# Dense node path: reflected y weights, bias carried by a scalar, half-width bias matmul

A Trainium2 kernel in raw Bass, reviewed for correctness before it was run.

## The reference

~~~python
import numpy as np
import jax
import jax.numpy as jnp
def _softmax(x, axis=-1):
    return jax.nn.softmax(x, axis=axis)
def _gelu(x):
    return jax.nn.gelu(x, approximate=True)
def _silu(x):
    return jax.nn.silu(x)
def _sigmoid(x):
    return jax.nn.sigmoid(x)
def _layernorm(x, axis=-1, eps=1e-05):
    m = jnp.mean(x, axis=axis, keepdims=True)
    v = jnp.var(x, axis=axis, keepdims=True)
    return (x - m) / jnp.sqrt(v + eps)
def _scatter_add(tgt, idx, src, axis=0):
    return tgt.at[idx].add(src)
def _segment_sum(src, seg, n):
    return jax.ops.segment_sum(src, seg, n)
kernel_name = 'mk_gnn_resnorm_d2_gnn_r64_06a3cc'
def setup_inputs(seed: int=0):
    np.random.seed(seed)
    _w = jnp.asarray
    def _rec_inputs():
        import jax
        import jax.numpy as jnp
        _gk = jax.random.key(seed)
        x = -0.0008691 + 1 * jax.random.normal(jax.random.fold_in(_gk, 1), (100000, 128), jnp.float32)
        src = jax.random.randint(jax.random.fold_in(_gk, 2), (25000,), 0, 100000, jnp.int32)
        dst = jnp.minimum((100000 * jax.random.uniform(jax.random.fold_in(_gk, 3), (25000,)) ** 2.0).astype(jnp.int32), 99999)
        _o = jnp.argsort(dst, stable=True)
        src = src[_o]
        dst = dst[_o]
        return (x, src, dst)
    x, src, dst = _rec_inputs()
    def _L0_gnn_setup():
        import jax, jax.numpy as jnp
        import numpy as np
        N_ATOMS = 10000
        N_EDGES = 10000
        IN_F = 128
        OUT_F = 128
        key = jax.random.key(seed)
        k1, k2, k3, k4, k5, k6 = jax.random.split(key, 6)
        atom_features = jax.random.normal(k1, (N_ATOMS, IN_F), dtype=jnp.float32)
        edge_indices = jax.random.randint(k2, (2, N_EDGES), 0, N_ATOMS, dtype=jnp.int64)
        bm_lim = 1.0 / np.sqrt(IN_F * 2)
        bu_lim = 1.0 / np.sqrt(IN_F + OUT_F)
        W_msg = jax.random.uniform(k3, (IN_F * 2, OUT_F), jnp.float32, -bm_lim, bm_lim)
        b_msg = jax.random.uniform(k4, (OUT_F,), jnp.float32, -bm_lim, bm_lim)
        W_upd = jax.random.uniform(k5, (IN_F + OUT_F, OUT_F), jnp.float32, -bu_lim, bu_lim)
        b_upd = jax.random.uniform(k6, (OUT_F,), jnp.float32, -bu_lim, bu_lim)
        return {'atom_features': atom_features, 'edge_indices': edge_indices, 'W_msg': W_msg, 'b_msg': b_msg, 'W_upd': W_upd, 'b_upd': b_upd}
    _L0_gnn_all = _L0_gnn_setup()
    _L0_gnn_in = {k: v for k, v in _L0_gnn_all.items() if k in ('W_msg', 'b_msg', 'W_upd', 'b_upd')}
    del _L0_gnn_all
    def _L1_gnn_setup():
        import jax, jax.numpy as jnp
        import numpy as np
        N = 50000
        E = 25000
        IN = 128
        OUT = 128
        H = 4
        HD = OUT // H
        key = jax.random.key(seed)
        k1, k2, k3, k4, k5 = jax.random.split(key, 5)
        x = jax.random.normal(k1, (N, IN), dtype=jnp.float32)
        edge_index = jax.random.randint(k2, (2, E), 0, N, dtype=jnp.int64)
        W = jax.random.normal(k3, (OUT, IN), dtype=jnp.float32) * (1.0 / np.sqrt(IN))
        att_src = jax.random.normal(k4, (1, H, HD), dtype=jnp.float32) * 0.1
        att_dst = jax.random.normal(k5, (1, H, HD), dtype=jnp.float32) * 0.1
        return {'x': x, 'edge_index': edge_index, 'W': W, 'att_src': att_src, 'att_dst': att_dst}
    _L1_gnn_all = _L1_gnn_setup()
    _L1_gnn_in = {k: v for k, v in _L1_gnn_all.items() if k in ('W', 'att_src', 'att_dst')}
    del _L1_gnn_all
    return {'x': x, 'src': src, 'dst': dst, 'L0_gnn_W_msg': _L0_gnn_in['W_msg'], 'L0_gnn_b_msg': _L0_gnn_in['b_msg'], 'L0_gnn_W_upd': _L0_gnn_in['W_upd'], 'L0_gnn_b_upd': _L0_gnn_in['b_upd'], 'L1_gnn_W': _L1_gnn_in['W'], 'L1_gnn_att_src': _L1_gnn_in['att_src'], 'L1_gnn_att_dst': _L1_gnn_in['att_dst']}
def reference(x, src, dst, L0_gnn_W_msg, L0_gnn_b_msg, L0_gnn_W_upd, L0_gnn_b_upd, L1_gnn_W, L1_gnn_att_src, L1_gnn_att_dst):
    import jax
    import jax.numpy as jnp
    def _L0_gnn_ref(atom_features, edge_indices, W_msg, b_msg, W_upd, b_upd):
        import jax, jax.numpy as jnp
        import numpy as np
        N_ATOMS = 10000
        N_EDGES = 10000
        IN_F = 128
        OUT_F = 128
        src, dst = (edge_indices[0], edge_indices[1])
        edge_in = jnp.concatenate([atom_features[src], atom_features[dst]], axis=-1)
        messages = edge_in @ W_msg + b_msg
        agg = jax.ops.segment_sum(messages, dst, num_segments=atom_features.shape[0])
        upd_in = jnp.concatenate([atom_features, agg], axis=-1)
        return upd_in @ W_upd + b_upd
    def _L1_gnn_ref(x, edge_index, W, att_src, att_dst):
        import jax, jax.numpy as jnp
        import numpy as np
        N = 50000
        E = 25000
        IN = 128
        OUT = 128
        H = 4
        HD = OUT // H
        n = x.shape[0]
        loops = jnp.arange(n, dtype=edge_index.dtype)
        ei = jnp.concatenate([edge_index, jnp.stack([loops, loops])], axis=1)
        src, dst = (ei[0], ei[1])
        h = (x @ W.T).reshape(n, H, HD)
        a_src = jnp.sum(h * att_src, axis=-1)
        a_dst = jnp.sum(h * att_dst, axis=-1)
        alpha = a_src[src] + a_dst[dst]
        alpha = jax.nn.leaky_relu(alpha, negative_slope=0.2)
        m = jax.ops.segment_max(alpha, dst, num_segments=n)
        e = jnp.exp(alpha - m[dst])
        s = jax.ops.segment_sum(e, dst, num_segments=n)
        e = e / s[dst]
        msg = h[src] * (e[:, :, None] + 1.0)
        out = jax.ops.segment_sum(msg, dst, num_segments=n)
        return out.reshape(n, -1)
    edge_index = jnp.stack([src, dst])
    x = _layernorm(x + _L0_gnn_ref(x, edge_index, L0_gnn_W_msg, L0_gnn_b_msg, L0_gnn_W_upd, L0_gnn_b_upd), axis=-1)
    x = _layernorm(x + _L1_gnn_ref(x, edge_index, L1_gnn_W, L1_gnn_att_src, L1_gnn_att_dst), axis=-1)
    return x
_drawn_inputs = setup_inputs
def setup_inputs(seed=0):
    import zlib
    import numpy as np
    out = dict(_drawn_inputs(seed))
    spreads = {}
    factors = {'L0_gnn_b_msg': 8.0, 'L1_gnn_att_dst': 4.43}
    for name, (base, spread) in spreads.items():
        noise = np.random.default_rng([zlib.crc32(name.encode()), seed]).standard_normal(out[name].shape)
        drawn = base * np.exp(spread * noise) if base else spread * noise
        out[name] = jnp.asarray(drawn.astype(out[name].dtype))
    for name, factor in factors.items():
        out[name] = (out[name] * factor).astype(out[name].dtype)
    return out
~~~

## The kernel before

This version passed the check below.

Parts that the change does not touch are left out, as marked.

~~~python
from contextlib import ExitStack
import numpy as np
import concourse.bass as bass
from concourse import mybir
F32, BF16, F16, I32 = mybir.dt.float32, mybir.dt.bfloat16, mybir.dt.float16, mybir.dt.int32
ALU = mybir.AluOpType
ACT = mybir.ActivationFunctionType
AX = mybir.AxisListType
P = 128
EPS = 1e-5
ROOT_EPS = EPS ** 0.5
SLOPE = 0.2
BIG = 1e30
TINY = 1e-30
ROUND = 1.5 * 2.0 ** 30
NO_ROW = 1e6
EARLY_FROM = ((0, 110), (28, 120))
LATE_N = 2688
SOFT_BACK1 = 2
SOFT_MAX = 10
SOFT_BACK2 = 15
SOFT_EXP = 18
SOFT_EXP2 = 20
SOFT_SUM = 21
SOFT_BACK3 = 27
SOFT_W = 30
def build(nc, x, src, dst, w_msg, b_msg, w_upd, b_upd, w_att, att_src, att_dst, out, y_rows, src_rows, node_rows, h_rows, src_cols,
          late_rows, late_idx):
    N, D = x.shape
    E = src.shape[0]
    H, HD = att_src.shape[1], att_src.shape[2]
    T = -(-E // P)
    ST = 4
    NV = T // ST
    J = 4
    GROUP = P * J
    FULL = N // GROUP
    TAIL = (N - FULL * GROUP) // J
    NG = FULL + 1
    C_MORE = range(2, NV, 5)
    B_LESS = range(3, NV - 4, 5)
# ... lines 42 to 44 left out
    D_DENSE = NG - D0
# ... lines 46 to 48 left out
    NU = T // 2
    A_LOOK, A_NU = 8, 40
    LP = P
    LT = LATE_N // LP
    LS = -(-LT // 4)
# ... lines 54 to 58 left out
    EDGES_LAST = E - (P - 1) * T
    HA, HB = D + H, D + 2 * H
    SENT = N
# ... lines 62 to 65 left out
    with ExitStack() as ctx:
        def sb(name, shape, dt=F32):
            return ctx.enter_context(nc.sbuf_tensor(name, shape, dt))
        def sem(name):
            return ctx.enter_context(nc.semaphore(name))
        def sems(name, n):
            return [sem(f"{name}{k}") for k in range(n)]
        bank = ctx.enter_context(nc.psum_tensor("bank", [P, 8, 512], F32))
# ... lines 74 to 109 left out
        diff16 = hA.rearrange("p h t -> p (h t)")[:, T:T + P // 2].bitcast(F16)
        src_b2 = hB.rearrange("p h t -> p (h t)")[:, 0:4 * P].rearrange("p (k c) -> p k c", k=2)
        ge = hB.rearrange("p h t -> p (h t)")[:, 4 * P:6 * P].bitcast(F16).rearrange("p (k c) -> p k c", k=2)
        carry4 = sb("carry4", [P, H])
        carry_row = sb("carry_row", [P, D])
        carry_deg = sb("carry_deg", [P, 1])
        carry_from = sb("carry_from", [P, P])
        back_from = sb("back_from", [P, P])
        ident = sb("ident", [P, P])
        ones_f = sb("ones_f", [P, P])
        ones_b = sb("ones_b", [P, P], BF16)
        w_yz = sb("w_yz", [P, 2 * D])
        w_m1 = sb("w_m1", [P, D])
        w_m2 = sb("w_m2", [P, D])
        w_ha = sb("w_ha", [P, D + 2 * H])
        w_h, w_a = w_ha[:, 0:D], w_ha[:, D:D + 2 * H]
        bias_yz, bias_y, bias_c = [sb(name, [P, 4 * D], BF16) for name in ("bias_yz", "bias_y", "bias_c")]
        x_in = sb("x_in", [P, 4, J * D])
        x_t = sb("x_t", [P, 2, J * D])
        out_st = sb("out_st", [P, 4, J * D])
        q_z = sb("q_z", [P, 2, 2])
        root_z = sb("root_z", [P, 2, 2])
        s_z = sb("s_z", [P, 2, 2])
        eps_col = sb("eps_col", [P, 4])
        junk = sb("junk", [P, D])
        squares = sb("squares", [P, 2, 2, 2 * D], BF16)
        squares_e = sb("squares_e", [P, ST, D], BF16)
        ring = sb("ring", [P, 4, ST * D])
        e_t = sb("e_t", [P, 2, ST * D])
        delta = sb("delta", [P, 2, ST * D])
        y_src = delta
# ... lines 141 to 162 left out
        head_mask, means = misc[:, 16:16 + H], misc[:, 32:36]
        part = y_e[:, 0, :]
        bias_f = part[:, 0:3 * D]
        rest = x1_t[:, :]
        bias_rest = rest[:, 0:3 * D]
        acc_b = node[:, 0, 0:3 * D]
        piece = node[:, 1, 0:2 * D].bitcast(BF16)[:, 0:3 * D]
        src_loaded, dst_loaded, w_loaded = sem("src_loaded"), sem("dst_loaded"), sem("w_loaded")
        att_loaded = sem("att_loaded")
        pool_const = sem("pool_const")
        keys_made, look_pe, look_ready, src_cols_saved = sem("keys_made"), sem("look_pe"), sem("look_ready"), sem("src_cols_saved")
        src_b_landed, ge_made, look_made, found = sems("src_b_landed", 4), sem("ge_made"), sem("look_made"), sem("found")
        code_made, q_made_rows = sem("code_made"), sem("q_made_rows")
        masks_made, masks_chain = sem("masks_made"), sem("masks_chain")
        setup_dve, setup_pe, weights_ready = sem("setup_dve"), sem("setup_pe"), sem("weights_ready")
        x_loaded, out_stored = sems("x_loaded", 4), sems("out_stored", 4)
        xt_made, xt_ready, yz_made = sem("xt_made"), sem("xt_ready"), sem("yz_made")
        stats_done, q_made, s_made, out_ready = sem("stats_done"), sem("q_made"), sem("s_made"), sem("out_ready")
        root_done, ms_made, root_o_done = sem("root_done"), sem("ms_made"), sem("root_o_done")
        src_landed, src_saved, scanned = sems("src_landed", 4), sems("src_saved", 2), sem("scanned")
        a1_made, at_ready, a2_made, ysrc_made = sem("a1_made"), sem("at_ready"), sem("a2_made"), sem("ysrc_made")
        carry_made, carry_ready, carry_done = sem("carry_made"), sem("carry_ready"), sem("carry_done")
        dst_landed = sems("dst_landed", 4)
        sums_made, e1_made, et_ready, e2_made = sem("sums_made"), sem("e1_made"), sem("et_ready"), sem("e2_made")
        delta_made, y_made, sq_done, r_made = sem("delta_made"), sem("y_made"), sem("sq_done"), sem("r_made")
        x1_made, e3_made, x1t_ready, e4_made = sem("x1_made"), sem("e3_made"), sem("x1t_ready"), sem("e4_made")
        a_kept = sem("a_kept")
# ... lines 190 to 211 left out
        XT_BANK, YZ_BANK = 0, 2
# ... lines 213 to 247 left out
        W_FROM, W_STEPS = 2, 16
# ... lines 249 to 270 left out
        def late_part(v):
            return [part for part in late_parts if part[0] <= v < part[1]][0]
        def late_of(table, part):
            v0, v1, early, first = part
            w = (v1 - v0) * ST
# ... lines 276 to 280 left out
        LAST_C = group(D0 - 1)
        block = ctx.enter_context(nc.Block())
        @block.sync
        def _(sp):
# ... lines 285 to 288 left out
            sp.dma_start(w_nat, w_att[:, :]).then_inc(w_loaded, 16)
            sp.dma_start(b_rows, b_upd.rearrange("(a d) -> a d", a=1).to_broadcast([P, D])).then_inc(w_loaded, 16)
            sp.dma_start(bm_row, b_msg.rearrange("(a d) -> a d", a=1).to_broadcast([P, D])).then_inc(w_loaded, 16)
            with nc.allow_non_contiguous_dma(reason="attention vectors as columns, 512 B each"):
                sp.dma_start(att_col[:, 0:1], att_src.rearrange("o h (c u) -> (o h c) u", u=1)).then_inc(att_loaded, 16)
# ... lines 294 to 315 left out
            def store_out(g):
                n, u, k = g
                sp.wait_ge(out_ready, 2 * n + 2)
                if isinstance(n, int) and n == NG - 1:
                    sp.dma_start(out_tail, out_st[0:TAIL, k, :]).then_inc(out_stored[k], 16)
# ... lines 321 to 342 left out
            def step_a(v, i, s, g, first):
                if v == 4:
# ... lines 345 to 347 left out
                    for part in late_parts:
                        v0, v1, early, first = part
                        sp.dma_start(late_of(late_idx, part), dst_inner[early:P, v0 * ST:v1 * ST]).then_inc(late_idx_saved, 16)
                dense(g)
                if 0 <= v - A_LOOK + 3 < A_NU:
# ... lines 353 to 420 left out
            def store_late(v):
                sp.wait_ge(fin_made, v + 1)
                part = late_part(v)
                sp.dma_start(step_cols(late_of(late_rows, part), v - part[0]),
                             rows[part[2]:P, v * ST:(v + 1) * ST, :].rearrange("p a d -> p (a d)")).then_inc(late_saved, 16)
            for v in range(3):
                load_d(v)
# ... lines 428 to 453 left out
        def _(pool):
# ... lines 455 to 503 left out
            for v in range(NV):
# ... lines 505 to 507 left out
                for j in range(ST):
                    t = v * ST + j
                    pool.indirect_dma_start(tile_of(ring, k, j), None, y_rows.rearrange("p (t d) -> (p t) d", d=D),
                                            bass.IndirectOffsetOnAxis(ap=q_i[:, t:t + 1], axis=0),
                                            bounds_check=last_edge, oob_is_err=False).then_inc(ds_landed[k], 16)
            pool.wait_ge(node_stored[0], 16 * (NV // 2 + 1))
            pool.wait_ge(node_stored[1], 16 * (NV // 2))
# ... lines 515 to 542 left out
            for k in range(LS):
                pool.wait_ge(late_loaded, 16 * LS)
                for i in range(4 * k, min(4 * k + 4, LT)):
                    pool.indirect_dma_start(out[:, :], bass.IndirectOffsetOnAxis(ap=late_i[0:LP, i:i + 1], axis=0),
                                            late_buf(k)[0:LP, (i % 4) * D:(i % 4 + 1) * D], None, bounds_check=last_node,
                                            oob_is_err=False).then_inc(late_scattered, 16)
            pool.wait_ge(first_fin, 1)
            pool.indirect_dma_start(out[:, :], bass.IndirectOffsetOnAxis(ap=first_write[:, :], axis=0), first_out, None,
                                    bounds_check=last_node, oob_is_err=False).then_inc(first_scattered, 16)
            pool.wait_ge(out_scattered, 16 * T)
            pool.wait_ge(late_scattered, 16 * LT)
            pool.wait_ge(first_scattered, 16)
        @block.tensor
        def _(pe):
# ... lines 557 to 576 left out
            def transpose_x(g):
                n, u, k = g
                parts = parts_of(g)
                pe.wait_ge(x_loaded[k], 16 * (u + 1))
                atleast(pe, xt_ready, n)
                for j in range(J):
                    mm = pe.transpose(bank[:, XT_BANK, j * P:j * P + parts], x_in[0:parts, k, j * D:(j + 1) * D],
                                      ident[0:parts, 0:parts])
                mm.then_inc(xt_made, 1)
            def make_yz(g):
                n, u, k = g
                parts = parts_of(g)
                pe.wait_ge(xt_ready, n + 1)
                for half in range(2):
                    atleast(pe, out_ready, 2 * n + half - 1)
                    b = YZ_BANK + half
                    pe.matmul(bank[0:parts, b, :], ones_b[:, 0:parts], bias_yz[:, :], start=True, stop=True)
                    for j in range(2):
                        r = (2 * half + j) * P
                        mm = pe.matmul(bank[0:parts, b, j * 256:j * 256 + 256], x_t[:, k % 2, r:r + parts], w_yz[:, :],
                                       start=False, stop=True, skip_group_check=True)
                    mm.then_inc(yz_made, 1)
            def transpose4(b, buf):
                for j in range(ST):
                    mm = pe.transpose(bank[:, b, j * P:(j + 1) * P], buf[:, j * D:(j + 1) * D], ident[:, :])
                return mm
            def a1(v, i, s):
                pe.wait_ge(src_landed[s % 4], 16 * ST * (i + 1 if s < 4 else i + 2))
                atleast(pe, at_ready, v)
                transpose4(1, ring[:, s % 4, :]).then_inc(a1_made, 1)
            def a2(v, s):
                pe.wait_ge(at_ready, v + 1)
                atleast(pe, ysrc_made, v)
                atleast(pe, scanned, v * ST)
                b = 4
                pe.matmul(bank[:, b, :], ones_b[:, :], bias_y[:, :], start=True, stop=True)
                pe.matmul(bank[:, b + 1, :], ones_b[:, :], bias_c[:, :], start=True, stop=True)
                for j in range(ST):
                    c = slice(j * P, (j + 1) * P)
                    pe.matmul(bank[:, b, c], e_t[:, s % 2, c], w_yz[:, 0:D], start=False, stop=True, skip_group_check=True)
                    mm = pe.matmul(bank[:, b + 1, c], e_t[:, s % 2, c], w_m1[:, :], start=False, stop=True,
                                   skip_group_check=True)
                mm.then_inc(a2_made, 1)
            def look_setup(v):
                if v == 2:
                    pe.wait_ge(keys_made, 1)
                    pe.transpose(bank[:, 6, 0:P], src_half[:, 0:P], ident[:, :])
                    pe.transpose(bank[0:T - P, 6, P:2 * P], src_half[:, P:T], ident[:, :]).then_inc(look_pe, 1)
                if v == 4:
                    pe.wait_ge(look_ready, 1)
                    pe.matmul(bank[:, 6, 0:2 * T], diff16, keys16, start=True, stop=True).then_inc(look_pe, 1)
            def look_bank(u):
                return (6 if u < A_NU else 4) + u % 2
            def look_up(u):
# ... lines 631 to 636 left out
                for a in range(2):
# ... lines 638 to 640 left out
                    mm = pe.matmul(bank[:, look_bank(u), c:c + T + 1], ge[:, u % 2, a * P:(a + 1) * P], look[:, 1, :],
                                   start=False, stop=True)
                mm.then_inc(look_made, 1)
            def step_a(v, i, s, g, first):
                transpose_x(g)
# ... lines 646 to 657 left out
                if isinstance(v, int) and v == 0:
                    pe.wait_ge(at_ready, NV)
                atleast(pe, et_ready, v)
                transpose4(1, ring[:, (s + 1) % 4, :]).then_inc(e1_made, 1)
            def e2(v, s):
                pe.wait_ge(et_ready, v + 1)
                atleast(pe, y_made, v)
                if v == 0:
                    pe.wait_ge(found, A_NU)
                pe.matmul(bank[:, 6, :], ones_b[:, :], bias_y[:, :], start=True, stop=True)
                for j in range(ST):
                    c = slice(j * P, (j + 1) * P)
                    pe.matmul(bank[:, 6, c], e_t[:, s % 2, c], w_yz[:, 0:D], start=False, stop=True, skip_group_check=True)
                    mm = pe.matmul(bank[:, 7, c], e_t[:, s % 2, c], w_m2[:, :], start=True, stop=True)
                mm.then_inc(e2_made, 1)
            def e3(v, k):
                pe.wait_ge(x1_made, v + 1)
                atleast(pe, a_kept, v)
                if v == 0:
                    pe.wait_ge(carry_done, 1)
                transpose4(4, node[:, k, :]).then_inc(e3_made, 1)
            def e4(v):
                pe.wait_ge(x1t_ready, v + 1)
                for j in range(ST):
                    mm = pe.matmul(bank[:, 4 + j // 2, (j % 2) * HB:(j % 2 + 1) * HB], x1_t[:, j * P:(j + 1) * P],
                                   w_ha[:, :], start=True, stop=True)
                mm.then_inc(e4_made, 1)
            def step_b(v, i, s, gs, first):
                for g in gs:
# ... lines 687 to 713 left out
            def c4(v, k):
# ... lines 715 to 718 left out
                for j in range(ST):
                    mm = pe.matmul(bank[:, 6 + j // 2, (j % 2) * HA:(j % 2 + 1) * HA], e_t[:, k, j * P:(j + 1) * P],
                                   w_ha[:, 0:HA], start=True, stop=True)
                mm.then_inc(c4_made, 1)
            def step_c(v, i, s, gs, first):
                g = gs[0]
# ... lines 725 to 752 left out
            def total_terms(v, s):
# ... lines 754 to 756 left out
                pe.matmul(bank[:, 4 + s, :], ident[:, :], rows[:, v * ST:(v + 1) * ST, :].rearrange("p a d -> p (a d)"),
                          start=False, stop=True).then_inc(total_made, 1)
            def step_d(v, i, s, g, done):
                if g is not None:
# ... lines 761 to 765 left out
                total_x1(v, s)
                total_terms(v, s)
            over_d_steps(step_d)
            pe.matmul(bank[:, 1, 0:D], carry_from[:, :], rows[:, T - 1, :], start=True, stop=False).then_inc(tail_carried, 1)
            pe.wait_ge(first_x1_landed, 16)
            pe.matmul(bank[:, 1, 0:D], ident[:, :], first_x1, start=False, stop=False)
            pe.wait_ge(first_self_made, 1)
            pe.matmul(bank[:, 1, 0:D], ident[:, :], first_self, start=False, stop=False)
            pe.wait_ge(first_sum_landed, 16)
            pe.matmul(bank[:, 1, 0:D], ident[:, :], first_sum, start=False, stop=True).then_inc(first_total, 1)
        @block.scalar
        def _(act):
            def mean_square(out1, in_, squares_to):
                return nc.scalar.activation(squares_to, in_, ACT.Square, scale=float(D) ** -0.5, accum_out=out1)
            def dense_stats(g):
                n, u, k = g
                parts = parts_of(g)
                for half in range(2):
                    act.wait_ge(yz_made, 2 * n + half + 1)
                    for j in range(2):
                        last = mean_square(q_z[0:parts, half, j:j + 1], bank[0:parts, YZ_BANK + half, j * 256:j * 256 + 256],
                                           squares[0:parts, half, j, :])
                    last.then_inc(stats_done, 1)
                    act.wait_ge(stats_done, 2 * n + half + 1)
                    atleast(act, s_made, 2 * n + half - 1)
                    nc.scalar.activation(root_z[0:parts, half, :], q_z[0:parts, half, :], ACT.Sqrt,
                                         bias=eps_col[0:parts, 1:2]).then_inc(root_done, 1)
            def keep_a1(v, k):
                act.wait_ge(a1_made, v + 1)
                atleast(act, a2_made, v - 1)
                nc.scalar.copy(e_t[:, k, :], bank[:, 1, :]).then_inc(at_ready, 1)
            def keep_ysrc(v, i, s):
                act.wait_ge(a2_made, v + 1)
                atleast(act, src_saved[s % 2], 16 * (fills(v) - 1))
# ... lines 800 to 808 left out
            def keep_e1(v, k):
# ... lines 810 to 812 left out
                atleast(act, e2_made, v - 1)
                nc.scalar.copy(e_t[:, k, :], bank[:, 1, :]).then_inc(et_ready, 1)
            def keep_e3(v):
                act.wait_ge(e3_made, v + 1)
                atleast(act, e4_made, v)
                nc.scalar.copy(x1_t[:, :], bank[:, 4, :]).then_inc(x1t_ready, 1)
            def edge_squares(v, rows_of, used, done):
# ... lines 820 to 823 left out
                act.wait_ge(ms_made, v + 1 if done is sq_done else v + 1 + NV)
                nc.scalar.activation(root_e[:, :], ms_e[:, :], ACT.Sqrt, bias=eps_col[:, 1:2]).then_inc(done, 1)
            def keep_h(v):
                act.wait_ge(e4_made, v + 1)
# ... lines 828 to 848 left out
            def keep_c3(v, k):
                act.wait_ge(c3_made, v + 1)
                atleast(act, c4_made, v - 1)
                nc.scalar.copy(e_t[:, k, :], bank[:, 1, :]).then_inc(yt_ready, 1)
            def step_c(v, i, s, gs, first):
                if not first:
# ... lines 855 to 868 left out
            def keep_xt_d(g):
                n, u, k = g
                parts = parts_of(g)
                act.wait_ge(xt_made, n + 1)
                act.wait_ge(yz_made, 2 * n - 2)
                src4 = bank[:, XT_BANK, :].rearrange("p (j r) -> p j r", j=J)[:, :, 0:parts]
                dst4 = x_t[:, k % 2, :].rearrange("p (j r) -> p j r", j=J)[:, :, 0:parts]
                nc.scalar.copy(dst4, src4).then_inc(xt_ready, 1)
            def root(b):
                k = halves_of(b)
                act.wait_ge(mv_made, b + 1)
                atleast(act, rstd_made, b)
                nc.scalar.activation(root_o[:, k, :], mv[:, k, :, 1], ACT.Sqrt, bias=eps_col[:, 0:1]).then_inc(root_o_done, 1)
            def finish(v):
                act.wait_ge(norm_ready, batch(v) + 1)
# ... lines 884 to 911 left out
            act.wait_ge(first_chain, 5)
            nc.scalar.activation(first_mv[:, 2:3], first_mv[:, 1:2], ACT.Sqrt, bias=eps_col[:, 0:1]).then_inc(first_root_done, 1)
            act.wait_ge(first_chain, 7)
            nc.scalar.activation(first_out, bank[:, 1, 0:D], ACT.Identity, bias=first_mv[:, 4:5], scale=first_mv[:, 3:4]
                                 ).then_inc(first_fin, 1)
        @block.vector
        def _(dve):
            v_ = nc.vector
            chain = {"setup": 0, "masks": 0, "soft": 0, "first": 0}
            def mask_step(ins):
                chain["masks"] += 1
                ins.then_inc(masks_chain, 1)
# ... lines 924 to 928 left out
            def make_masks():
# ... lines 930 to 955 left out
                v_.tensor_tensor(first_at[:, :], first_n[:, 0:1], first_base[:, :], ALU.add)
                mask_step(v_.tensor_scalar(first_n[:, 1:2], first_n[:, 1:2], float(-2 * N), float(2 * N), ALU.mult, ALU.add))
                v_.tensor_tensor(first_write[:, :], first_n[:, 1:2], dst_i[:, 0:1], ALU.add)
                v_.tensor_scalar(carry_from[:, :], ident[:, :], ends[:, 0:1], None, ALU.mult)
                v_.tensor_scalar(back_from[:, :], ident[:, :], ends[:, 1:2], None, ALU.mult)
                v_.tensor_tensor_scan(deg[:, :], same[:, :], ones_t, 0.0, ALU.mult, ALU.add).then_inc(masks_made, 1)
                dve.wait_ge(masks_made, 1)
            def make_weights():
                dve.wait_ge(pool_const, 8)
                dve.wait_ge(w_loaded, 7 * 16)
                mask_step(v_.tensor_tensor(u_x, u_x, ident[:, :], ALU.add))
                mask_step(centre(w_cx, u_x, 0))
                mask_step(centre(u_a, u_a, 1))
                mask_step(centre(b_rows, b_rows, 2))
                dve.wait_ge(att_loaded, 32)
                v_.tensor_scalar(att_blk[:, 0:H], head_mask, att_col[:, 0:1], None, ALU.mult)
                v_.tensor_scalar(att_blk[:, H:2 * H], head_mask, att_col[:, 1:2], None, ALU.mult).then_inc(setup_dve, 1)
                make_masks()
                dve.wait_ge(setup_pe, 3)
                for m in range(3):
                    v_.tensor_copy(tr[m], bank[:, 0, m * P:(m + 1) * P])
                v_.tensor_copy(bias_t, bank[:, 1, 0:2 * P])
                mask_step(v_.tensor_copy(w_h[:, :], bank[:, 0, 3 * P:4 * P]))
                mask_step(v_.scalar_tensor_tensor(w_zy, w_h[:, :], 2.0, ident[:, :], ALU.mult, ALU.add))
                centre(w_zy, w_zy, 3).then_inc(setup_dve, 1)
                dve.wait_ge(setup_dve, 2)
                v_.scalar_tensor_tensor(carry_from[:, :], bank[:, 1, 2 * P:3 * P], ends[:, 1:2], upper, ALU.is_equal, ALU.mult)
                mask_step(v_.tensor_scalar(means[:, 0:1], ends[:, 0:1], 1.0, None, ALU.mult))
                v_.tensor_scalar(tr[3], upper, -1.0, 1.0, ALU.mult, ALU.add)
                mask_step(v_.tensor_scalar(junk[:, :], ident[:, :], -1.0, None, ALU.mult))
                mask_step(v_.tensor_tensor(tr[3], tr[3], junk[:, :], ALU.add))
                v_.scalar_tensor_tensor(back_from[:, :], bank[:, 1, 3 * P:4 * P], ends[:, 0:1], tr[3], ALU.is_equal, ALU.mult
                                        ).then_inc(carry_ready, 1)
                dve.wait_ge(setup_pe, 4)
                v_.tensor_scalar(w_m1[:, :], bank[:, 2, 0:P], ROOT_EPS, None, ALU.mult)
                v_.tensor_scalar(w_m2[:, :], bank[:, 2, P:2 * P], ROOT_EPS, None, ALU.mult)
                v_.tensor_scalar(w_yz[:, 0:D], w_cx, ROOT_EPS, None, ALU.mult)
                v_.tensor_copy(w_yz[:, D:2 * D], bank[:, 3, 0:P])
                v_.tensor_copy(w_a[:, :], bank[:, 3, 2 * P:2 * P + 2 * H])
                v_.tensor_scalar(part[:, 0:D], b_rows, ROOT_EPS, None, ALU.mult)
                v_.tensor_copy(part[:, D:2 * D], bank[:, 3, P:2 * P])
                mask_step(v_.tensor_scalar(part[:, 2 * D:3 * D], bank[:, 2, 2 * P:3 * P], ROOT_EPS, None, ALU.mult))
                mask_step(v_.tensor_copy(piece, bias_f))
                mask_step(v_.tensor_scalar(acc_b, piece, ident[:, 0:1], None, ALU.mult))
                mask_step(v_.tensor_tensor(bias_rest, bias_f, piece, ALU.subtract))
                mask_step(v_.tensor_copy(piece, bias_rest))
                mask_step(v_.scalar_tensor_tensor(acc_b, piece, ident[:, 1:2], acc_b, ALU.mult, ALU.add))
                mask_step(v_.tensor_tensor(bias_f, bias_rest, piece, ALU.subtract))
                mask_step(v_.scalar_tensor_tensor(acc_b, bias_f, ident[:, 2:3], acc_b, ALU.mult, ALU.add))
                for bias, blocks in ((bias_yz, (0, 1)), (bias_y, (0, 0)), (bias_c, (2, 2))):
                    for c, m in enumerate(blocks):
                        last = v_.tensor_copy(bias[:, :].rearrange("p (a c) -> p a c", a=2)[:, :, c * D:(c + 1) * D],
                                              acc_b[:, m * D:(m + 1) * D].rearrange("p (u d) -> p u d", u=1
                                                                                    ).to_broadcast([P, 2, D]))
                last.then_inc(weights_ready, 1)
            def keep_xt(g):
                n, u, k = g
                parts = parts_of(g)
                dve.wait_ge(xt_made, n + 1)
                atleast(dve, yz_made, 2 * n - 2)
                src4 = bank[:, XT_BANK, :].rearrange("p (j r) -> p j r", j=J)[:, :, 0:parts]
                dst4 = x_t[:, k % 2, :].rearrange("p (j r) -> p j r", j=J)[:, :, 0:parts]
                v_.tensor_copy(dst4, src4).then_inc(xt_ready, 1)
            def finish_dense(g):
                for half in range(2):
                    finish_half(g, half)
            def finish_half(g, half):
                n, u, k = g
                parts = parts_of(g)
                m = 2 * n + half + 1
                if half == 0:
                    atleast(dve, out_stored[k], 16 * u)
                dve.wait_ge(root_done, m)
                v_.reciprocal(s_z[0:parts, half, :], root_z[0:parts, half, :]).then_inc(s_made, 1)
                dve.wait_ge(s_made, m)
                z2 = bank[0:parts, YZ_BANK + half, :].rearrange("p (j c) -> p j c", j=2)[:, :, D:2 * D]
                s2 = s_z[0:parts, half, :].rearrange("p (j u) -> p j u", u=1).to_broadcast([parts, 2, D])
                o2 = out_st[0:parts, k, half * 2 * D:(half + 1) * 2 * D].rearrange("p (j d) -> p j d", j=2)
                v_.tensor_tensor(o2, z2, s2, ALU.mult).then_inc(out_ready, 1)
            def scan_tile(v, s, j):
                t = v * ST + j
                got = bank[:, 5, j * D:(j + 1) * D]
                if isinstance(t, int) and t == 0:
                    v_.tensor_copy(rows[:, 0, :], got).then_inc(scanned, 1)
                    return
                dve.wait_ge(scanned, t)
                v_.scalar_tensor_tensor(rows[:, bass.ds(t, 1), :].rearrange("p a d -> p (a d)"),
                                        rows[:, bass.ds(t - 1, 1), :].rearrange("p a d -> p (a d)"),
                                        same[:, bass.ds(t, 1)], got, ALU.mult, ALU.add).then_inc(scanned, 1)
            def make_keys(v):
                if v == 1:
                    mask_step(v_.tensor_scalar(key_hi, key_h, ROUND, None, ALU.add))
                    mask_step(v_.tensor_scalar(key_hi, key_hi, ROUND, None, ALU.subtract))
                    mask_step(v_.tensor_tensor(key_lo, key_h, key_hi, ALU.subtract))
                    v_.tensor_copy(keys16[:, 0:T], key_hi)
                    v_.tensor_copy(keys16[:, T:2 * T], key_lo)
                    mask_step(v_.tensor_copy(diff16, ident[:, :]))
                    v_.tensor_tensor(diff16[:, 1:P], ident[:, 1:P], ident[:, 0:P - 1], ALU.subtract).then_inc(keys_made, 1)
                if v == 3:
                    dve.wait_ge(look_pe, 1)
# ... lines 1056 to 1138 left out
            def make_x1(v, k, stored):
                dve.wait_ge(sq_done, v + 1)
                v_.reciprocal(r_e[:, :], root_e[:, :]).then_inc(r_made, 1)
                dve.wait_ge(r_made, v + 1)
                atleast(dve, node_stored[k], stored)
# ... lines 1144 to 1190 left out
            def spread_terms():
                dve.wait_ge(a_kept, NV)
                soft(v_.tensor_tensor(heads(hA), node_a[:, H:2 * H, :], bc(is_last), ALU.mult))
                soft(back_scan(hA, None), wait=False)
                assert chain["soft"] == SOFT_BACK1
                dve.wait_ge(soft_dve, chain["soft"])
# ... lines 1197 to 1206 left out
            def make_r2(v):
                dve.wait_ge(sq2_done, v + 1)
                atleast(dve, h2_made, v)
                v_.reciprocal(r_e[:, :], root_e[:, :]).then_inc(r2_made, 1)
            def keep_h2(v, k):
                dve.wait_ge(r2_made, v + 1)
# ... lines 1213 to 1231 left out
            def alpha_max(v):
                now = bass.ds(v * ST, ST)
                dve.wait_ge(alpha_made, 3 * v + 2)
                v_.tensor_tensor(hE[:, :, now], hE[:, :, now], hD[:, :, now], ALU.max).then_inc(alpha_made, 1)
            def end_of_four(u):
                if u % 4 == 3 or u == NU - 1:
# ... lines 1238 to 1282 left out
            for h in range(H):
                last = v_.tensor_scalar(rest[:, h * P:(h + 1) * P], ident[:, :], hB[:, h, T - 1:T], None, ALU.mult)
            soft(last, wait=False)
            assert chain["soft"] == SOFT_MAX
            v_.tensor_scalar(junk[:, :], back_from[:, :], BIG, -BIG, ALU.mult, ALU.add).then_inc(masks_chain, 1)
            chain["masks"] += 1
            dve.wait_ge(masks_chain, chain["masks"])
# ... lines 1290 to 1297 left out
            soft(v_.tensor_tensor(heads(hA), heads(hE), bc(is_last), ALU.mult))
            soft(back_scan(hA, None), wait=False)
            assert chain["soft"] == SOFT_BACK2
            dve.wait_ge(soft_dve, chain["soft"])
            dve.wait_ge(soft_pe, 3)
            soft(v_.tensor_copy(carry4[:, :], bank[:, 4, 0:H]))
            soft(add_carry(hA, in_tail))
            soft(v_.tensor_tensor(heads(hB), heads(hD), heads(hA), ALU.subtract), wait=False)
            assert chain["soft"] == SOFT_EXP
            soft(v_.tensor_tensor(heads(hC), heads(hC), heads(hA), ALU.subtract))
            soft(v_.tensor_scalar(heads(hC), heads(hC), 0.0, None, ALU.min), wait=False)
            assert chain["soft"] == SOFT_EXP2
            dve.wait_ge(soft_act, 1)
            for h in range(H):
                last = v_.tensor_tensor_scan(hA[:, h, :], same[:, :], hB[:, h, :], 0.0, ALU.mult, ALU.add)
            soft(last, wait=False)
            assert chain["soft"] == SOFT_SUM
            dve.wait_ge(soft_dve, chain["soft"])
# ... lines 1316 to 1321 left out
            soft(v_.tensor_tensor(heads(hA), heads(hD), bc(is_last), ALU.mult))
            soft(back_scan(hA, None), wait=False)
            assert chain["soft"] == SOFT_BACK3
            dve.wait_ge(soft_dve, chain["soft"])
# ... lines 1326 to 1352 left out
            def edge_sum(v, j):
                t = v * ST + j
                dve.wait_ge(weighted, v + 1)
                if isinstance(t, int) and t == 0:
                    v_.tensor_copy(junk[:, 0:1], ident[:, 0:1]).then_inc(summed, 1)
                    return
                dve.wait_ge(summed, t)
# ... lines 1360 to 1375 left out
            def moments_of(b):
# ... lines 1377 to 1379 left out
                v_.tensor_tensor(cv_sum[:, k, :], bn6[:, k, :, 2], bn6[:, k, :, 5], ALU.add)
                v_.tensor_tensor(m_diff[:, k, :], bn6[:, k, :, 1], bn6[:, k, :, 4], ALU.subtract).then_inc(diff_made, 1)
                dve.wait_ge(diff_made, b + 1)
                v_.scalar_tensor_tensor(m_sq[:, k, :], m_diff[:, k, :], 0.25, m_diff[:, k, :], ALU.mult, ALU.mult
# ... lines 1384 to 1387 left out
            def scales(b):
                k = halves_of(b)
                dve.wait_ge(root_o_done, b + 1)
                atleast(dve, fin_made, steps_of(b)[0])
                v_.reciprocal(rstd[:, k, :], root_o[:, k, :]).then_inc(rstd_made, 1)
                dve.wait_ge(rstd_made, b + 1)
                v_.scalar_tensor_tensor(shift[:, k, :], mv[:, k, :, 0], -0.5, rstd[:, k, :], ALU.mult, ALU.mult
# ... lines 1395 to 1443 left out
            first_step(v_.scalar_tensor_tensor(first_mv[:, 1:2], first_mv[:, 1:2], 1.0 / D, first_mv[:, 5:6], ALU.mult, ALU.add),
                       wait=False)
            dve.wait_ge(first_root_done, 1)
            first_step(v_.reciprocal(first_mv[:, 3:4], first_mv[:, 2:3]))
            first_step(v_.scalar_tensor_tensor(first_mv[:, 4:5], first_mv[:, 0:1], -0.5, first_mv[:, 3:4], ALU.mult, ALU.mult),
                       wait=False)
_INS = ["x", "src", "dst", "L0_gnn_W_msg", "L0_gnn_b_msg", "L0_gnn_W_upd", "L0_gnn_b_upd", "L1_gnn_W", "L1_gnn_att_src",
        "L1_gnn_att_dst"]
def kernel(**inputs):
# ... lines 1453 to 1456 left out
    for name in _INS:
        a = np.ascontiguousarray(inputs[name])
        arrays[f"in_{name}"] = a
        args.append(nc.dram_tensor(f"in_{name}", a.shape, mybir.dt.from_np(a.dtype), kind="ExternalInput").ap())
    n, d = inputs["x"].shape
    tiles = -(-inputs["src"].shape[0] // P)
    out = nc.dram_tensor("out", (n, d), F32, kind="ExternalOutput").ap()
    y_rows = nc.dram_tensor("y_rows", (P, tiles * d), F32, kind="Internal").ap()
    src_rows = nc.dram_tensor("src_rows", (P, tiles * d), F32, kind="Internal").ap()
    node_rows = nc.dram_tensor("node_rows", (P, tiles * d), F32, kind="Internal").ap()
    h_rows = nc.dram_tensor("h_rows", (P, tiles * d), F32, kind="Internal").ap()
    src_cols = nc.dram_tensor("src_cols", (tiles, P), F32, kind="Internal").ap()
    late_rows = nc.dram_tensor("late_rows", (LATE_N, d), F32, kind="Internal").ap()
    late_idx = nc.dram_tensor("late_idx", (LATE_N, 1), I32, kind="Internal").ap()
# ... lines 1471 to 1474 left out
~~~

## The change

In the dense path the y columns feed only a sum of squares, so any orthogonal map of them is free. The change builds a Householder reflection that sends the scaled y bias to a constant vector `beta`. It folds the reflection into `w_yz[:, 0:D]` and lets the Square activation add the constant through its bias operand. The bias matmul then covers only the 256 z columns of each bank instead of all 512. The z bias is stored less `beta`, and the final multiply restores it with one `scalar_tensor_tensor`. The edge path keeps the unreflected weights in a new `w_y`.

~~~diff
--- before.py
+++ after.py
@@ -118,13 +118,16 @@
         ident = sb("ident", [P, P])
         ones_f = sb("ones_f", [P, P])
         ones_b = sb("ones_b", [P, P], BF16)
         w_yz = sb("w_yz", [P, 2 * D])
+        w_y = sb("w_y", [P, D])
+        beta, beta_q, mirror = sb("beta", [P, 1]), sb("beta_q", [P, 1]), sb("mirror", [P, 4])
         w_m1 = sb("w_m1", [P, D])
         w_m2 = sb("w_m2", [P, D])
         w_ha = sb("w_ha", [P, D + 2 * H])
         w_h, w_a = w_ha[:, 0:D], w_ha[:, D:D + 2 * H]
-        bias_yz, bias_y, bias_c = [sb(name, [P, 4 * D], BF16) for name in ("bias_yz", "bias_y", "bias_c")]
+        bias_z = sb("bias_z", [P, 2 * D], BF16)
+        bias_y, bias_c = [sb(name, [P, 4 * D], BF16) for name in ("bias_y", "bias_c")]
         x_in = sb("x_in", [P, 4, J * D])
         x_t = sb("x_t", [P, 2, J * D])
         out_st = sb("out_st", [P, 4, J * D])
         q_z = sb("q_z", [P, 2, 2])
@@ -173,8 +176,9 @@
         keys_made, look_pe, look_ready, src_cols_saved = sem("keys_made"), sem("look_pe"), sem("look_ready"), sem("src_cols_saved")
         src_b_landed, ge_made, look_made, found = sems("src_b_landed", 4), sem("ge_made"), sem("look_made"), sem("found")
         code_made, q_made_rows = sem("code_made"), sem("q_made_rows")
         masks_made, masks_chain = sem("masks_made"), sem("masks_chain")
+        norm_b_made, beta_made = sem("norm_b_made"), sem("beta_made")
         setup_dve, setup_pe, weights_ready = sem("setup_dve"), sem("setup_pe"), sem("weights_ready")
         x_loaded, out_stored = sems("x_loaded", 4), sems("out_stored", 4)
         xt_made, xt_ready, yz_made = sem("xt_made"), sem("xt_ready"), sem("yz_made")
         stats_done, q_made, s_made, out_ready = sem("stats_done"), sem("q_made"), sem("s_made"), sem("out_ready")
@@ -589,14 +593,14 @@
                 pe.wait_ge(xt_ready, n + 1)
                 for half in range(2):
                     atleast(pe, out_ready, 2 * n + half - 1)
                     b = YZ_BANK + half
-                    pe.matmul(bank[0:parts, b, :], ones_b[:, 0:parts], bias_yz[:, :], start=True, stop=True)
                     for j in range(2):
                         r = (2 * half + j) * P
-                        mm = pe.matmul(bank[0:parts, b, j * 256:j * 256 + 256], x_t[:, k % 2, r:r + parts], w_yz[:, :],
-                                       start=False, stop=True, skip_group_check=True)
-                    mm.then_inc(yz_made, 1)
+                        pe.matmul(bank[0:parts, b, j * 256:j * 256 + 256], x_t[:, k % 2, r:r + parts], w_yz[:, :],
+                                  start=j == 0, stop=True, skip_group_check=True)
+                    pe.matmul(bank[0:parts, b, :].rearrange("p (j c) -> p j c", j=2)[:, :, D:2 * D], ones_b[:, 0:parts],
+                              bias_z[:, :], start=False, stop=True, skip_group_check=True).then_inc(yz_made, 1)
             def transpose4(b, buf):
                 for j in range(ST):
                     mm = pe.transpose(bank[:, b, j * P:(j + 1) * P], buf[:, j * D:(j + 1) * D], ident[:, :])
                 return mm
@@ -612,9 +616,9 @@
                 pe.matmul(bank[:, b, :], ones_b[:, :], bias_y[:, :], start=True, stop=True)
                 pe.matmul(bank[:, b + 1, :], ones_b[:, :], bias_c[:, :], start=True, stop=True)
                 for j in range(ST):
                     c = slice(j * P, (j + 1) * P)
-                    pe.matmul(bank[:, b, c], e_t[:, s % 2, c], w_yz[:, 0:D], start=False, stop=True, skip_group_check=True)
+                    pe.matmul(bank[:, b, c], e_t[:, s % 2, c], w_y[:, :], start=False, stop=True, skip_group_check=True)
                     mm = pe.matmul(bank[:, b + 1, c], e_t[:, s % 2, c], w_m1[:, :], start=False, stop=True,
                                    skip_group_check=True)
                 mm.then_inc(a2_made, 1)
             def look_setup(v):
@@ -666,9 +670,9 @@
                     pe.wait_ge(found, A_NU)
                 pe.matmul(bank[:, 6, :], ones_b[:, :], bias_y[:, :], start=True, stop=True)
                 for j in range(ST):
                     c = slice(j * P, (j + 1) * P)
-                    pe.matmul(bank[:, 6, c], e_t[:, s % 2, c], w_yz[:, 0:D], start=False, stop=True, skip_group_check=True)
+                    pe.matmul(bank[:, 6, c], e_t[:, s % 2, c], w_y[:, :], start=False, stop=True, skip_group_check=True)
                     mm = pe.matmul(bank[:, 7, c], e_t[:, s % 2, c], w_m2[:, :], start=True, stop=True)
                 mm.then_inc(e2_made, 1)
             def e3(v, k):
                 pe.wait_ge(x1_made, v + 1)
@@ -774,18 +778,20 @@
             pe.wait_ge(first_sum_landed, 16)
             pe.matmul(bank[:, 1, 0:D], ident[:, :], first_sum, start=False, stop=True).then_inc(first_total, 1)
         @block.scalar
         def _(act):
-            def mean_square(out1, in_, squares_to):
-                return nc.scalar.activation(squares_to, in_, ACT.Square, scale=float(D) ** -0.5, accum_out=out1)
+            act.wait_ge(norm_b_made, 1)
+            nc.scalar.activation(beta[:, :], mirror[:, 0:1], ACT.Sqrt, scale=1.0 / D).then_inc(beta_made, 1)
+            def mean_square(out1, in_, squares_to, bias=0.0):
+                return nc.scalar.activation(squares_to, in_, ACT.Square, scale=float(D) ** -0.5, bias=bias, accum_out=out1)
             def dense_stats(g):
                 n, u, k = g
                 parts = parts_of(g)
                 for half in range(2):
                     act.wait_ge(yz_made, 2 * n + half + 1)
                     for j in range(2):
                         last = mean_square(q_z[0:parts, half, j:j + 1], bank[0:parts, YZ_BANK + half, j * 256:j * 256 + 256],
-                                           squares[0:parts, half, j, :])
+                                           squares[0:parts, half, j, :], beta_q[0:parts, :])
                     last.then_inc(stats_done, 1)
                     act.wait_ge(stats_done, 2 * n + half + 1)
                     atleast(act, s_made, 2 * n + half - 1)
                     nc.scalar.activation(root_z[0:parts, half, :], q_z[0:parts, half, :], ACT.Sqrt,
@@ -969,8 +975,10 @@
                 mask_step(centre(b_rows, b_rows, 2))
                 dve.wait_ge(att_loaded, 32)
                 v_.tensor_scalar(att_blk[:, 0:H], head_mask, att_col[:, 0:1], None, ALU.mult)
                 v_.tensor_scalar(att_blk[:, H:2 * H], head_mask, att_col[:, 1:2], None, ALU.mult).then_inc(setup_dve, 1)
+                v_.scalar_tensor_tensor(junk[:, :], b_rows, ROOT_EPS * ROOT_EPS, b_rows, ALU.mult, ALU.mult,
+                                        accum_out=mirror[:, 0:1]).then_inc(norm_b_made, 1)
                 make_masks()
                 dve.wait_ge(setup_pe, 3)
                 for m in range(3):
                     v_.tensor_copy(tr[m], bank[:, 0, m * P:(m + 1) * P])
@@ -978,8 +986,20 @@
                 mask_step(v_.tensor_copy(w_h[:, :], bank[:, 0, 3 * P:4 * P]))
                 mask_step(v_.scalar_tensor_tensor(w_zy, w_h[:, :], 2.0, ident[:, :], ALU.mult, ALU.add))
                 centre(w_zy, w_zy, 3).then_inc(setup_dve, 1)
                 dve.wait_ge(setup_dve, 2)
+                dve.wait_ge(beta_made, 1)
+                v_.tensor_scalar(w_y[:, :], w_cx, ROOT_EPS, None, ALU.mult)
+                v_.tensor_scalar(beta_q[:, :], beta[:, :], float(D) ** -0.5, None, ALU.mult)
+                mask_step(v_.tensor_scalar(part[:, 0:D], b_rows, ROOT_EPS, beta[:, 0:1], ALU.mult, ALU.subtract))
+                v_.scalar_tensor_tensor(part[:, D:2 * D], w_y[:, :], 1.0, part[:, 0:D], ALU.mult, ALU.mult,
+                                        accum_out=mirror[:, 1:2])
+                mask_step(v_.scalar_tensor_tensor(part[:, 2 * D:3 * D], part[:, 0:D], 1.0, part[:, 0:D], ALU.mult, ALU.mult,
+                                                  accum_out=mirror[:, 2:3]))
+                mask_step(v_.tensor_scalar(mirror[:, 2:3], mirror[:, 2:3], TINY, -0.5, ALU.max, ALU.mult))
+                mask_step(v_.reciprocal(mirror[:, 3:4], mirror[:, 2:3]))
+                mask_step(v_.tensor_tensor(mirror[:, 1:2], mirror[:, 1:2], mirror[:, 3:4], ALU.mult))
+                mask_step(v_.scalar_tensor_tensor(w_yz[:, 0:D], part[:, 0:D], mirror[:, 1:2], w_y[:, :], ALU.mult, ALU.add))
                 v_.scalar_tensor_tensor(carry_from[:, :], bank[:, 1, 2 * P:3 * P], ends[:, 1:2], upper, ALU.is_equal, ALU.mult)
                 mask_step(v_.tensor_scalar(means[:, 0:1], ends[:, 0:1], 1.0, None, ALU.mult))
                 v_.tensor_scalar(tr[3], upper, -1.0, 1.0, ALU.mult, ALU.add)
                 mask_step(v_.tensor_scalar(junk[:, :], ident[:, :], -1.0, None, ALU.mult))
@@ -988,26 +1008,24 @@
                                         ).then_inc(carry_ready, 1)
                 dve.wait_ge(setup_pe, 4)
                 v_.tensor_scalar(w_m1[:, :], bank[:, 2, 0:P], ROOT_EPS, None, ALU.mult)
                 v_.tensor_scalar(w_m2[:, :], bank[:, 2, P:2 * P], ROOT_EPS, None, ALU.mult)
-                v_.tensor_scalar(w_yz[:, 0:D], w_cx, ROOT_EPS, None, ALU.mult)
                 v_.tensor_copy(w_yz[:, D:2 * D], bank[:, 3, 0:P])
                 v_.tensor_copy(w_a[:, :], bank[:, 3, 2 * P:2 * P + 2 * H])
                 v_.tensor_scalar(part[:, 0:D], b_rows, ROOT_EPS, None, ALU.mult)
-                v_.tensor_copy(part[:, D:2 * D], bank[:, 3, P:2 * P])
+                v_.tensor_scalar(part[:, D:2 * D], bank[:, 3, P:2 * P], beta[:, 0:1], None, ALU.subtract)
                 mask_step(v_.tensor_scalar(part[:, 2 * D:3 * D], bank[:, 2, 2 * P:3 * P], ROOT_EPS, None, ALU.mult))
                 mask_step(v_.tensor_copy(piece, bias_f))
                 mask_step(v_.tensor_scalar(acc_b, piece, ident[:, 0:1], None, ALU.mult))
                 mask_step(v_.tensor_tensor(bias_rest, bias_f, piece, ALU.subtract))
                 mask_step(v_.tensor_copy(piece, bias_rest))
                 mask_step(v_.scalar_tensor_tensor(acc_b, piece, ident[:, 1:2], acc_b, ALU.mult, ALU.add))
                 mask_step(v_.tensor_tensor(bias_f, bias_rest, piece, ALU.subtract))
                 mask_step(v_.scalar_tensor_tensor(acc_b, bias_f, ident[:, 2:3], acc_b, ALU.mult, ALU.add))
-                for bias, blocks in ((bias_yz, (0, 1)), (bias_y, (0, 0)), (bias_c, (2, 2))):
-                    for c, m in enumerate(blocks):
-                        last = v_.tensor_copy(bias[:, :].rearrange("p (a c) -> p a c", a=2)[:, :, c * D:(c + 1) * D],
-                                              acc_b[:, m * D:(m + 1) * D].rearrange("p (u d) -> p u d", u=1
-                                                                                    ).to_broadcast([P, 2, D]))
+                for bias, m, times in ((bias_z, 1, 2), (bias_y, 0, 4), (bias_c, 2, 4)):
+                    last = v_.tensor_copy(bias[:, :].rearrange("p (a c) -> p a c", a=times),
+                                          acc_b[:, m * D:(m + 1) * D].rearrange("p (u d) -> p u d", u=1
+                                                                                ).to_broadcast([P, times, D]))
                 last.then_inc(weights_ready, 1)
             def keep_xt(g):
                 n, u, k = g
                 parts = parts_of(g)
@@ -1030,9 +1048,9 @@
                 dve.wait_ge(s_made, m)
                 z2 = bank[0:parts, YZ_BANK + half, :].rearrange("p (j c) -> p j c", j=2)[:, :, D:2 * D]
                 s2 = s_z[0:parts, half, :].rearrange("p (j u) -> p j u", u=1).to_broadcast([parts, 2, D])
                 o2 = out_st[0:parts, k, half * 2 * D:(half + 1) * 2 * D].rearrange("p (j d) -> p j d", j=2)
-                v_.tensor_tensor(o2, z2, s2, ALU.mult).then_inc(out_ready, 1)
+                v_.scalar_tensor_tensor(o2, z2, beta[0:parts, :], s2, ALU.add, ALU.mult).then_inc(out_ready, 1)
             def scan_tile(v, s, j):
                 t = v * ST + j
                 got = bank[:, 5, j * D:(j + 1) * D]
                 if isinstance(t, int) and t == 0:
~~~

## The check

The check is the build for the chip, then a run in the instruction-level simulator with its race detector on. The run must end, and the outputs must be finite and agree with the reference within bounds. The ways it can end:

A. it passes
B. a data race: two accesses to the same memory (SBUF, PSUM or DRAM) that nothing orders, a PSUM bank conflict among them
C. a semaphore race: a wait that different increments can meet, or an increment or clear that is not ordered with a wait and can change what the wait sees
D. deadlock or hang: instructions wait on each other for ever, whether the build finds the cycle, the simulator stops, or the run times out
E. NaN or inf turns up in an output or on the way
F. wrong values: finite, but they differ from the reference by more than the check allows
G. a read of memory that was never written or still holds another tile's data, or an access out of bounds
H. the build refuses the kernel: no space, an operand or instruction that the hardware rules do not allow, or a check of the builder such as low-precision accumulation
I. the chip stops the program with an error

## The review, before the run

**Algebra.** With b = `ROOT_EPS * b_rows`, `mirror[:, 0]` is |b|² and `beta` is |b|/sqrt(D). The vector v = b − beta gives w_yz = w_y + v·(w_y·v)·(−2/v·v), a reflection that takes b to beta·1. Square computes D^-0.5·(in + beta). The y columns lack exactly beta, and the z columns were biased by b_z − beta, so both come out right. `finish_half` computes (z + beta)·s. An inexact ACT Sqrt cancels in z and touches only a term weighted by eps. Because b is centred, v·v is about 2|b|², near 1e-6. The `TINY` guard is idle and nothing overflows.

**PSUM written bits.** This place needs the most care.
- The j=0 matmul has `start=j == 0`. By the Trainium skill's PSUM page, that clears the bits of the whole 2 KiB bank on the quadrants written.
- The j=1 matmul, without start, finds columns 256–511 clear and overwrites them.
- The bias matmul then finds bits set on 128–255 and 384–511 and adds.
- A start on both j would have lost the first z block's bits; the code avoids this.
- The tail group (40 partitions) uses the same partition range in all three matmuls.

**yz_made.** There is still one increment per half, now on the last of the three matmuls, so `2 * n + half + 1` holds. Bank reuse is still guarded by `atleast(pe, out_ready, 2 * n + half - 1)`.

**New semaphores.** ACT now begins with `act.wait_ge(norm_b_made, 1)`.
- DVE reaches that increment after `pool_const`, `w_loaded` and `att_loaded`. The visible loads are issued on SP, and no ACT instruction precedes the wait.
- DVE then waits `beta_made`, which ACT posts straight away. There is no cycle, and each semaphore is incremented once.

**Cross-engine ordering.**
- `mirror[:, 0:1]`: DVE to ACT by `norm_b_made`. DVE later writes only columns 1–3.
- `beta`: ACT to DVE by `beta_made`.
- `beta_q`: written by DVE before `weights_ready`. ACT reads it after `yz_made`, whose producer needs those weights, so the order is transitive.
- `w_y` and `w_yz` are complete before `weights_ready`.

**DVE chain.** Each dependent read follows a `mask_step`. The unguarded writes (`w_y`, `beta_q`, `mirror[:, 1:2]` and `part[:, D:2 * D]` among them) precede a guarded instruction in the same queue. The old code already used this pattern for `tr[3]` and `junk`. `part` is rewritten only after the guarded `w_yz` write has finished reading it.

**Earlier use of `part`.** It is now written before `setup_pe` reaches 4. It aliases `y_e[:, 0, :]`. If another setup operand of PE's fourth group lived there, this would be a race. The visible aliases use `x1_t` and `node`, and `b_rows` and `w_cx` must be distinct because they are read beside it. The remaining aliases are in omitted lines.

**Shapes.**
- `bias_z` is [P, 256] against an output of [parts, 2, 128], with equal element counts. A builder that insists on equal ranks would refuse it.
- The new `scalar_tensor_tensor` has two free dimensions per operand and only one PSUM input.
- `tensor_scalar` mixes an immediate and a pointer scalar, which the engine allows.
- The bias copies use times 2, 4, 4 and match 2D, 4D, 4D.

**Accumulator output.** `accum_out` on `scalar_tensor_tensor` must mean a sum. Even a different reduction would barely move the output, because y enters only with weight eps.

**Space.** `w_y` adds 512 B per partition and `bias_z` frees 512 B. The small columns add 24 B before padding.

**Remaining users.** Both edge matmuls, `a2` and `e2`, moved to `w_y` with the unreflected `bias_y`. The visible `mean_square` caller passes `beta_q`; any other caller keeps a zero bias.

Least trusted: the three-matmul sequence in `make_yz`, for its 3-D output and its reliance on whole-bank clearing. Next comes the early write to `part`.

Chances: A 81%, B 5%, C 1%, D 2%, E 1%, F 4%, G 1%, H 5%, I 0%.

Forecast: A.

## The result

The version passed the check. It also gave the right result on a Trainium2 chip.

## Which parts matter

Each of these was run through the same check:

- the change without its part at lines 982 to 992 (from `v_.scalar_tensor_tensor(carry_from[:, :], bank[:, 1, 2 * P:3 * P], end`) of the kernel before: failed with a data race ("RaceCondition: Single-core race (core 0) / READ(beta) without proper synchronization with prior op WRITE(beta) which is Activation instruction #1, but this READ is only synchronized with Activation instructions through #0. / Prior Instruction I-10708 : ACT Activation wait:S[norm_b_made]>=1 out=[dt.float32@beta_set:[[1, 128], [1, 1]]] in=[dt.float32@mirror_set:[[4, 128], [1, 1]], 0, 0.0078125, 0] func=ActivationFunctionType.Sqrt  update:S[beta_made]++1")

## Why

The full change passed the check and gave the right result on a chip. One further run left a part out. The explanations of the other places come from reading the code.

**The hand-over of `beta`.** ACT computes `beta` once, after `act.wait_ge(norm_b_made, 1)`, and posts `beta_made`. DVE takes it with `dve.wait_ge(beta_made, 1)` before its first read. That one wait covers every later DVE read, because each comes after it in the same queue: `beta_q`, `part[:, 0:D]`, the subtraction on `part[:, D:2 * D]`, and each `scalar_tensor_tensor` in `finish_half`.

The run without the part at lines 982 to 992 shows that the wait is needed. That part holds the wait and the reflection, and the removal of the old write of `w_yz[:, 0:D]` at line 992. Without it, the first DVE read of `beta` left in program order is `v_.tensor_scalar(part[:, D:2 * D], bank[:, 3, P:2 * P], beta[:, 0:1], None, ALU.subtract)`. The tool reported a READ(beta) "only synchronized with Activation instructions through #0", while the write is Activation instruction #1. The report does not name the reading instruction. The intervening DVE waits on `setup_pe` did not order the read after ACT's write.

That run also left `w_y`, `beta_q` and `mirror[:, 1:4]` unwritten. The race stopped it first, so it says nothing about the reflection.

**No cycle.** DVE posts `norm_b_made` just before `make_masks()` and waits for `beta_made` only after `dve.wait_ge(setup_dve, 2)`. ACT needs nothing else in between. Had the accumulation into `mirror[:, 0:1]` been put after the `beta_made` wait, each engine would have waited for the other (not run).

**Written bits in `make_yz`.** The j=0 matmul starts the bank and clears its bits. The j=1 matmul finds columns 256–511 clear and overwrites them. The bias matmul then finds bits set on 128–255 and 384–511 and adds. The Trainium skill's PSUM page gives this rule: a start clears the bits of the whole bank on the quadrants written. With a start on both j, the second would clear the bits of columns 128–255, and the bias would replace the first z block (not run). All three matmuls use the same `parts`, so the tail group obeys the same argument.

**Counts.** `yz_made` still rises once per half, now on the last of three matmuls, so `act.wait_ge(yz_made, 2 * n + half + 1)` sees a complete bank. Had the increment stayed on the j=1 matmul, ACT could have read the bank before the bias was added (not run).

**Numbers.** `beta` is |b|/sqrt(D); the tool's operand 0.0078125 is 1/128, so D is 128. With v = b − beta, v·b is half of v·v, so the reflection sends b to the constant `beta`. The sum of squares of the y columns is unchanged, and the Square bias `beta_q` supplies the constant scaled by D^-0.5. The z bias is stored less `beta`, and `beta` returns both in Square and in `finish_half`, so an inexact square root cancels there up to rounding. The edge path needs the true y, and both `a2` and `e2` read the unreflected `w_y`.

**Early use of `part`.** It is now written before `setup_pe` reaches 4. Some aliases of setup operands are in omitted lines. The pass with the race detector on shows no unordered access there, but the printed code does not let a reader prove it.

**Not settled.** No run isolates the start flags, the reflection or the `TINY` guard. Nothing shows whether the change made the kernel faster.

## On a chip

The version also gave the right result on a Trainium2 chip. Bits left by an earlier kernel do not matter in `make_yz`, since the j=0 start clears them (the code and the PSUM skill page); no chip timing is shown.

## The review in hindsight

The forecast was right. The step that decided it was tracing the written bits through the three matmuls ("The j=1 matmul, without start, finds columns 256–511 clear and overwrites them"), together with pairing each new cross-engine access with a semaphore.

The line "`beta`: ACT to DVE by `beta_made`" named the ordering that the run with the part left out confirmed. The review did not say that this single wait must also cover the later read in `part[:, D:2 * D]`, the first one left in program order in that run; the report does not name the reading instruction. The reads in `finish_half` also stand behind `dve.wait_ge(root_done, m)`, which ACT posts after it has made `beta`, so the run does not show that they depend on this wait.

The doubts about the 3-D output against a [P, 256] operand and about the early write to `part` were fair. The build and the race detector closed them. The remark that a different accumulator reduction "would barely move the output" was not worked out and no run tests it; `mirror[:, 2:3]` is inverted, so the claim deserved a bound.

## What to carry to other kernels

When a value made once on one engine gets several readers on another, find the first reader in program order and check that something orders it after the write, such as a wait on the producer's semaphore, a wait on one that a later compute instruction of the producing engine posts (as `root_done` is for `beta` in `finish_half` here), or one that is transitive to it through another engine (as `yz_made` is for `beta_q` here). Here a run without that part, wait included, raced on a later reader that other waits did not cover. When a matmul that started a whole PSUM bank is narrowed or moved, go through the bank's columns again: one start on the first matmul, whose output covers the quadrants that the others write, overwrite where the bits are clear, add where they are set, and the semaphore increment on the last matmul.
